# A change to a kernel

A Trainium2 kernel in raw Bass. Each change is traced through the code before it is run; then its result is given, and at the end why.

## The inputs

From the reference program:

~~~python
kernel_name = 'mk_conv_seq_d2_conv_nchw512_80eca2'
~~~

The reference program's inputs, by name, type and shape:

~~~text
x: float32 [8, 512, 32, 32]
L0_conv_Wq: float32 [512, 512]
L0_conv_bq: float32 [512]
L0_conv_Wk: float32 [512, 512]
L0_conv_bk: float32 [512]
L0_conv_Wv: float32 [512, 512]
L0_conv_bv: float32 [512]
L0_conv_Wo: float32 [512, 512]
L0_conv_bo: float32 [512]
L0_conv_gamma: float32 [512]
L0_conv_beta: float32 [512]
L1_conv_gamma: float32 [512]
L1_conv_beta: float32 [512]
L1_conv_w_qkv: float32 [1536, 512]
L1_conv_b_qkv: float32 [1536]
L1_conv_w_proj: float32 [512, 512]
L1_conv_b_proj: float32 [512]
~~~

## The kernel

This version passes the check below. Parts that the changes do not touch are left out, as marked.

~~~python
from contextlib import ExitStack
import numpy as np
import concourse.bass as bass
from concourse import mybir
F32 = mybir.dt.float32
F32R = mybir.dt.float32r
ALU = mybir.AluOpType
ACT = mybir.ActivationFunctionType
AX_X = mybir.AxisListType.X
B, C, N = 8, 512, 1024
P = 128
HEADS = 8
D = C // HEADS
CT = C // P
NT = N // P
HALF = 512
NH = N // HALF
GROUPS = 32
GC = C // GROUPS
EPS = 1e-5
XT_SLOTS = 4
SLOTS = 3
GRAN = 16
HI, LO = 0, 1
THREE = ((HI, HI), (HI, LO), (LO, HI))
class Arena:
    def __init__(self, tensor, size):
        self.tensor, self.size, self.at = tensor, size, 0
    def take(self, *shape):
        n = int(np.prod(shape))
        assert self.at + n <= self.size, (self.at, n, self.size)
        view = self.tensor[:, self.at:self.at + n]
        self.at += n
        if len(shape) > 1:
            names = "abcdef"[:len(shape)]
            view = view.rearrange(f"p ({' '.join(names)}) -> p {' '.join(names)}",
                                  **dict(zip(names[1:], shape[1:])))
        return view
def f(ap):
    return ap.bitcast(F32)
def build(nc, x, wq_t, wv_t, wk, wo_t, bq0, bv0, bk0, bo0, gamma0, beta0, gamma1, beta1, w1, bqkv1, bproj1, out):
    y_dram = nc.dram_tensor("y_dram", [B, C, N], F32).ap()
    xn_dram = nc.dram_tensor("xn_dram", [B, P, 2, CT, N], F32R).ap()
    w1_dram = nc.dram_tensor("w1_dram", [GRAN, P, 2, CT, P], F32R).ap()
    x_v = x.rearrange("b (j p) n -> b p j n", p=P)
    y_v = y_dram.rearrange("b (j p) n -> b p j n", p=P)
    out_v = out.rearrange("b (j p) n -> b p j n", p=P)
    def rows(w):
        return w.rearrange("(j p) m -> p j m", p=P)
    def column(v):
        return v.rearrange("(j p) -> p j", p=P)
    with ExitStack() as ctx:
        def sb(name, shape, dt):
            return ctx.enter_context(nc.sbuf_tensor(name, shape, dt))
        def sem(name):
            return ctx.enter_context(nc.semaphore(name))
        R_SIZE, A_SIZE = 265 * 128, 64 * 256
# ... lines 58 to 87 left out
        probs = a1.take(SLOTS, 2, N)
        res32 = probs[:, 0:2].rearrange("p a h n -> p (a h) n")
        res_end = f(xn[:, 0])
        hi_slot = probs[:, SLOTS - 1].bitcast(F32R)
        y_row = a1.take(N)
# ... lines 93 to 99 left out
        SMALL = 680
# ... lines 101 to 128 left out
        psum = [ctx.enter_context(nc.psum_tensor(f"psum{i}", [P, 2, HALF], F32)) for i in range(4)]
        def bank(i):
            return psum[i // 2][:, i % 2, :]
# ... lines 132 to 173 left out
        y_loaded = [sem("y_loaded0"), sem("y_loaded12"), sem("y_loaded3")]
        k_full = [sem("k_full0"), sem("k_full1")]
        k_free = [sem("k_free0"), sem("k_free1")]
        q_full = [sem("q_full0"), sem("q_full1")]
        q_free = [sem("q_free0"), sem("q_free1")]
        k_copied = sem("k_copied")
        k_step = sem("k_step")
        v_first_full, v_first_done = sem("v_first_full"), sem("v_first_done")
        sums_full, sums_copied = sem("sums_full"), sem("sums_copied")
        sums_inverted = sem("sums_inverted")
        quarters_inverted = sem("quarters_inverted")
        recip_spread = sem("recip_spread")
        turn_full, turn_read = sem("turn_full"), sem("turn_read")
        next_norm_ready = sem("next_norm_ready")
        xn_made = sem("xn_made")
        xn_hi_done = sem("xn_hi_done")
        xn_lo_done = sem("xn_lo_done")
        xn_split = sem("xn_split")
        xn_stored = [sem("xn_stored0"), sem("xn_stored1")]
        xn_loaded = sem("xn_loaded")
        work_full = sem("work_full")
        work_free = sem("work_free")
        qk_hi_done = sem("qk_hi_done")
        max_ready = sem("max_ready")
        max_reduced = sem("max_reduced")
        scores_full = sem("scores_full")
        probs_ready = sem("probs_ready")
        pv_done = sem("pv_done")
        sum_step = sem("sum_step")
        last_sums = sem("last_sums")
        end_added = sem("end_added")
        o_ready = sem("o_ready")
        o_normed = sem("o_normed")
        hid_hi_done = sem("hid_hi_done")
        hid_lo_done = sem("hid_lo_done")
        res_loaded = sem("res_loaded")
        res_scaled = sem("res_scaled")
        out_stored = [sem("out_stored0"), sem("out_stored1")]
        block = ctx.enter_context(nc.Block())
        def wide(v):
            return v.unsqueeze(2).to_broadcast([P, CT, B])
        def group(i):
            return bank(6 + i)[:, 0:CT * B].rearrange("p (j b) -> p j b", b=B)
        gn_root = root_tmp.rearrange("p (j b) -> p j b", b=B)
        T0, U0, A0, RING0 = NT, NT + CT, NT + 2 * CT, NT + 3 * CT
        G_S, T_S, U_S, A_S, SPLITS = NT, NT + CT, NT + 2 * CT, NT + 3 * CT, NT + 4 * CT
        G0 = [min(g, CT - 2) * P for g in range(CT)]
        AHEAD = 3
        U_STEPS = 5
        def ring_bank(t):
            return bank(4 + t % 4)
        def k_bank(half):
            return psum[2 * half][:, 1 - half]
        def max_copy(k):
            return mx[:, k % NH * HALF:(k % NH + 1) * HALF]
        def q_bank(half):
            return psum[3 - half][:, half]
        PAIRS = CT
        QK, MAXES = 2 * NH, NT * NH
        COPIED = tuple(range(3, MAXES - 2, 2))
        Q_OF, K_OF = 0, 1
        QK_ORDER = ((K_OF, 0), (K_OF, 1), (Q_OF, 0), (Q_OF, 1))
        K_STEPS, K_COPIES = 2, 3
        WORK0 = 2 * MAXES
        NEXT = 2 * MAXES
        WORK = PAIRS * NEXT + NT + CT * NH
        assert WORK % 2 == 0 and WORK0 % 2 == 0
        def qk_used(b, p):
            return (b * PAIRS + p + 2) * QK
        def proj_used(b, t, last):
            before = (PAIRS - 1) * NEXT if last else PAIRS * NEXT + NT
            return b * WORK + (WORK0 + before + t)
        FIRST_MADE = NH * CT
        STORED = CT // 2 * 2 * 16
        ONE = 1
        ADDS = 2 * (NT - 1) - 1
        QUARTER = D // 2
        SPREAD = 2 * NH * 2 * 16
        def spreads(b, p):
            return b * PAIRS + p
        NORMED0 = HID0 = ONE + NH
        def slot_row(i):
            return i - SLOTS if i >= SLOTS else NT - SLOTS + (i - NT) % SLOTS
        def proj_tiles(last):
            if last:
                return [(o, half) for half in range(NH) for o in range(CT)]
            return [(o, half) for o in range(CT) for half in range(NH)]
        def end_bank(t):
            i = t % 6
            return (psum[3], psum[0], psum[2])[i // 2][:, i % 2]
        SCALE = 1.0 / float(np.sqrt(D))
        LAST_SUMS = ONE + (B * PAIRS - 1) * ADDS
        class Tally:
            def __init__(self):
                self.base, self.n, self.started = 0, 0, False
            def start(self, b):
                self.base, self.n, self.started = b * WORK, WORK0, True
            def next(self):
                self.n += 1
                return self.base + self.n, bank(6 + self.n % 2)
            def next_pair(self):
                self.n += 2
                return self.base + self.n
            def pair(self, m):
                return self.base + self.n + 2 * (m + 1)
            def skip(self, pairs):
                self.n += 2 * pairs
            def upto(self, n=0):
                return self.base + self.n - n
        def mirror(part, i):
            n = CT - 1 - i
            of = bank(part)[:, 0:n * P].rearrange("p (g c) -> p g c", c=P)
            return gs[:, part, i + 1:CT, i * P:(i + 1) * P], of
        @block.sync
        def _(sp):
# ... lines 289 to 304 left out
            def store_y(b):
                for h in range(NH):
                    sp.wait_ge(y_ready, b * NH * CT + (h + 1) * CT)
                    sp.dma_start(y_v[b, :, :, h * HALF:(h + 1) * HALF], y32[:, h]).then_inc(y_stored[h], 16)
            def x_free(b):
                sp.wait_ge(x_lo_done, (b + 1) * CT)
                sp.wait_ge(ring_full, b * RING0 + NT)
# ... lines 312 to 318 left out
            for h in range(NH):
                sp.wait_ge(y_stored[h], 16 * (B - 1))
            sp.dma_start(y_first, y_v[0]).then_inc(y_first_loaded, 16)
            sp.wait_ge(m_full, B * CT)
            sp.wait_ge(gran_stored, GRAN * 16)
            def pieces(first, n):
                return f(w1_dram[first:first + n].rearrange("g p a j m -> p g (a j m)"))
            def load_stream(slot, first):
                sp.dma_start(f(w_s[:, slot].rearrange("p g a j m -> p g (a j m)")), pieces(first, 2)).then_inc(ws_loaded[slot], 16)
            def load_y(tb, first=False):
                if not first:
                    sp.wait_ge(xn_stored[1], (tb - 1) * STORED)
                sp.dma_start(y_row, y_v[tb, :, 0]).then_inc(y_loaded[0], 16)
            load_stream(1, 0)
            sp.dma_start(f(w_v1.rearrange("p g a j m -> p g (a j m)")), pieces(3 * CT, CT)).then_inc(wv1_loaded, 16)
            load_stream(0, 2)
            store_y(B - 1)
            for h in range(NH):
                sp.wait_ge(y_stored[h], 16 * B)
            for half in out_stored:
                sp.sem_inc(half, ONE)
            sp.sem_inc(recip_spread, ONE)
            def spread(b, p, rows=range(2)):
                sp.wait_ge(quarters_inverted, (spreads(b, p) + 1) * CT)
                sp.wait_ge(o_normed, NORMED0 + (b * PAIRS + p) * NH)
                for k in range(2 * NH):
                    for r in rows:
                        at = k // NH * D + r * QUARTER
                        sp.dma_start(recip[at:at + QUARTER, k % NH], sums4[k * QUARTER:(k + 1) * QUARTER]).then_inc(recip_spread, 16)
            load_y(1, True)
            sp.wait_ge(qk_hi_done, QK)
            load_stream(1, 4)
            def batch1(b, last, stage):
                sp.wait_ge(qk_hi_done, qk_used(b, 0))
                load_stream(0, 6)
                sp.wait_ge(qk_hi_done, qk_used(b, 1))
                load_stream(1, 10 if last else 0)
                if stage:
                    load_y(b + 2)
                spread(b, 0)
                sp.wait_ge(qk_hi_done, qk_used(b, 2))
                load_stream(0, 8)
                if last:
                    sp.dma_start(res_end, y_v[b]).then_inc(res_loaded, 16)
                else:
                    for half in xn_stored:
                        sp.wait_ge(half, (b + 1) * STORED)
                    sp.dma_start(f(xn), f(xn_dram[b + 1])).then_inc(xn_loaded, 16)
                spread(b, 1)
                if not last:
                    sp.wait_ge(qk_hi_done, qk_used(b, 3))
                    load_stream(1, 10)
                spread(b, 2)
                if last:
                    for t, (o, half) in enumerate(proj_tiles(last)):
                        cols = slice(half * HALF, (half + 1) * HALF)
                        sp.wait_ge(work_free, proj_used(b, t + 1, last))
                        sp.dma_start(out_v[b, :, o, cols], res32[:, o, cols]).then_inc(out_stored[o // 2], 16)
                else:
                    sp.wait_ge(sums_full, ONE + (b + 1) * PAIRS)
                    sp.dma_start(res32, y_v[b]).then_inc(res_loaded, 16)
                    spread(b, PAIRS - 1, (1,))
                    for o in range(CT):
                        sp.wait_ge(work_free, proj_used(b, proj_tiles(last).index((o, NH - 1)) + 1, last))
                        sp.dma_start(out_v[b, :, o], res32[:, o]).then_inc(out_stored[o // 2], 16)
                        if o % 2:
                            load_stream(o // 2, 2 + o // 2 * 2)
            with sp.Fori(0, B - 2) as b:
                batch1(b, False, True)
            batch1(B - 2, False, False)
            batch1(B - 1, True, False)
            for half in out_stored:
                sp.wait_ge(half, ONE + (B + 1) * CT // 2 * 16)
        @block.gpsimd
        def _(pool):
            pool.memset(eye_wide, 0.0).then_inc(pool_step, 1)
            pool.memset(eye, 0.0).then_inc(pool_step, 1)
            pool.memset(mask[:, :], 0.0).then_inc(pool_step, 1)
            pool.memset(group_avg, 1.0 / GC).then_inc(pool_step, 1)
            pool.memset(ones64, 1.0).then_inc(pool_step, 1)
            pool.memset(f(ms), 0.0).then_inc(pool_step, 1)
            pool.memset(f(u3), 0.0).then_inc(pool_step, 1)
            pool.wait_ge(pool_step, 7)
            mid = eye_wide[:, C - P:C]
            pool.affine_select(out=mid, in_=mid, compare_op=ALU.not_equal, fill=1.0, base=0,
                               pattern=[[-1, P]], channel_multiplier=1).then_inc(pool_step, 1)
            pool.wait_ge(pool_step, 8)
            pool.affine_select(out=eye, in_=eye, compare_op=ALU.not_equal, fill=1.0, base=0,
                               pattern=[[-1, P]], channel_multiplier=1).then_inc(pool_step, 1)
            for h in range(2):
                pool.wait_ge(pool_step, 9 + h)
                pool.affine_select(out=mask[D * h:D * h + 32, :], in_=mask[D * h:D * h + 32, :],
                                   compare_op=ALU.not_equal, fill=-1.0, base=0,
                                   pattern=[[-1, NT]], channel_multiplier=1).then_inc(pool_step, 1)
            blocks = group_avg.rearrange("p (g c) -> p g c", c=GC)
            pool.wait_ge(pool_step, 11)
            pool.affine_select(out=blocks, in_=blocks, compare_op=ALU.is_ge, fill=0.0, base=0,
                               pattern=[[-GC, P // GC], [0, GC]], channel_multiplier=1).then_inc(pool_step, 1)
# ... lines 417 to 433 left out
            def split_rows(tb):
                pool.dma_start(p_sum, y_v[tb, :, 1:3]).then_inc(y_loaded[1], 16)
                for j in range(CT):
                    pool.wait_ge(xn_hi_done, FIRST_MADE + (tb - 1) * CT + j + 1)
                    pool.tensor_tensor(raw[j].bitcast(F32R), raw[j], f(hi_slot[:, j % 2]), ALU.subtract).then_inc(xn_split, 1)
                    pool.wait_ge(xn_split, (tb - 1) * CT + j + 1)
                    pool.dma_start(f(xn_dram[tb, :, HI, j]), f(hi_slot[:, j % 2])).then_inc(xn_stored[j % 2], 16)
                    pool.dma_start(f(xn_dram[tb, :, LO, j]), raw[j]).then_inc(xn_stored[j % 2], 16)
                    if j == 0:
                        pool.wait_ge(xn_stored[0], (tb - 1) * STORED + STORED // 2)
                        pool.dma_start(y_row, y_v[tb, :, 3]).then_inc(y_loaded[2], 16)
            pool.wait_ge(norm_ready, 1)
            split_rows(1)
            def batch1(b, last, stage):
                for half in xn_stored:
                    pool.wait_ge(half, (b if last else b + 1) * STORED)
                for p in range(PAIRS):
                    last_pair = last and p == PAIRS - 1
                    pairs = b * PAIRS + p
                    for i in range(1, NT):
                        for half in range(1 if last_pair or i == NT - 1 else NH):
                            cols = slice(half * HALF, (half + 1) * HALF)
                            if i == 1 and half == 0 and not last_pair:
                                pool.wait_ge(sums_full, ONE + pairs)
                            pool.wait_ge(probs_ready, ONE + pairs * 2 * NT + 2 * i + half + 1)
# ... lines 459 to 465 left out
            with pool.Fori(0, B - 2) as b:
                batch1(b, False, True)
            batch1(B - 2, False, False)
            batch1(B - 1, True, False)
        @block.scalar
        def _(act):
            def hi(to, of):
                act.activation(to, of, ACT.Copy).then_inc(hi_done, 1)
            def w_hi(w):
                act.wait_ge(w_loaded[w % 2], 16 * (w // 2 + 1))
                act.activation((w_v, w_q, w_o, w_k)[w][:, HI], w32[:, w % 2], ACT.Copy).then_inc(w_hi_done, 1)
            def xt_hi(b, n, first=False):
                act.wait_ge(ring_full, b * RING0 + n + 1)
                if not first or n >= XT_SLOTS:
                    act.wait_ge(xt_used, b * NT + n - XT_SLOTS + 1)
                hi(xt[:, n % XT_SLOTS, HI], ring_bank(n))
            def batch(b, first, last):
                for n in range(0 if first else AHEAD, NT):
                    xt_hi(b, n, first)
                    if 3 <= n < 3 + CT:
                        if n == 3:
                            for h in range(NH):
                                act.wait_ge(x_loaded[h], b * 16 + 16)
                            if not first:
                                act.wait_ge(y_full, b * NH * CT)
                        act.activation(xs[:, HI, n - 3], x32[:, n - 3], ACT.Copy).then_inc(x_hi_done, 1)
# ... lines 492 to 520 left out
                for h in range(NH):
                    act.wait_ge(y_stored[h], b * 16)
                    act.wait_ge(y_counted, b * NH * CT)
                    for o in range(CT):
                        act.wait_ge(y_full, b * NH * CT + h * CT + o + 1)
                        act.activation(y32[:, h, o], bank(o), ACT.Identity, bias=c_vec[:, o:o + 1]).then_inc(y_ready, 1)
                    if h == 0 and not last:
                        for n in range(AHEAD):
                            xt_hi(b + 1, n)
            batch(0, True, False)
            with act.Fori(1, B - 1) as b:
                batch(b, False, False)
            batch(B - 1, False, True)
            work = Tally()
            def norm_first(u):
                j, half = u % CT, u // CT
                cols = slice(half * HALF, (half + 1) * HALF)
                act.activation(xn[:, HI, j, cols], y_first[:, j, cols], ACT.Identity, scale=xn_scale[:, j, 0:1],
                               bias=xn_bias[:, j, 0:1]).then_inc(xn_hi_done, 1)
            def norm_row(tb, j, scale, bias):
                made = FIRST_MADE + (tb - 1) * CT + j + 1
                act.wait_ge(y_loaded[(0, 1, 1, 2)[j]], tb * 16)
                act.activation(raw[j], raw[j], ACT.Identity, scale=scale, bias=bias).then_inc(xn_made, 1)
                act.wait_ge(xn_made, made)
                if j >= 2:
                    act.wait_ge(xn_stored[j % 2], (tb - 1) * STORED + STORED // 2)
                act.activation(hi_slot[:, j % 2], raw[j], ACT.Copy).then_inc(xn_hi_done, 1)
            def q_hi(pair, par, i, made):
                half = QK_ORDER[i][1]
                act.wait_ge(q_full[half], made + 1)
                act.activation(q_hl[:, par, HI, half * HALF:(half + 1) * HALF], q_bank(half), ACT.Identity,
                               bias=bqkv_c[:, pair:pair + 1]).then_inc(qk_hi_done, 1)
            def k_copies(pair, i, made):
                half = QK_ORDER[i][1]
                ps = k_bank(half)
                act.wait_ge(k_full[half], made + 1)
                act.activation(k_hi[half], ps, ACT.Identity,
                               bias=bqkv_c[:, CT + pair:CT + pair + 1]).then_inc(qk_hi_done, 1)
                if half == 0:
                    if not isinstance(made, int):
                        act.wait_ge(k_free[1], made)
                    act.activation(k_raw[:, 0:P], ps[:, 0:P], ACT.Identity, scale=0.0, bias=nbk_c[:, pair:pair + 1])
                else:
                    act.wait_ge(k_free[0], made + 1)
                    act.wait_ge(k_copied, made * K_COPIES + 1)
                    act.activation(k_raw[:, 0:P], k_raw[:, HALF:HALF + P], ACT.Copy).then_inc(k_copied, 1)
                    act.wait_ge(k_copied, made * K_COPIES + 2)
                act.activation(k_raw[:, P:P + HALF], ps, ACT.Copy).then_inc(k_copied, 1)
            def qk_hi(pair, par, i, made):
                if QK_ORDER[i][0] == K_OF:
                    k_copies(pair, i, made)
                else:
                    q_hi(pair, par, i, made)
            def copy_sums(b, p, of):
                pairs = b * PAIRS + p
                act.wait_ge(sums_full, ONE + pairs + 1)
                act.wait_ge(recip_spread, ONE + spreads(b, p) * SPREAD)
                act.activation(sums4, of, ACT.Copy).then_inc(sums_copied, 1)
            def spread_last(b):
                p = PAIRS - 1
                act.wait_ge(quarters_inverted, (spreads(b, p) + 1) * CT)
                act.wait_ge(o_normed, NORMED0 + (b * PAIRS + p) * NH)
                for k in range(2 * NH):
                    at = k // NH * D
                    act.dma_start(recip[at:at + QUARTER, k % NH], sums4[k * QUARTER:(k + 1) * QUARTER]).then_inc(recip_spread, 16)
            def scale_res(b, o, res):
                if o == 0:
                    act.wait_ge(res_loaded, (b + 1) * 16)
                act.activation(res32[:, o], res[:, o], ACT.Identity, scale=bn_scale[:, o:o + 1],
                               bias=res_bias[:, o:o + 1]).then_inc(res_scaled, 1)
            def copy_max(pairs, m):
                k = COPIED.index(m)
                act.wait_ge(work_full, work.pair(m))
                act.wait_ge(max_reduced, NH + pairs * len(COPIED) + k - 1)
                act.activation(max_copy(k), psum[3][:, 1], ACT.Copy).then_inc(work_free, 1)
            def hid_hi(b, pair, h):
                cols = slice(h * HALF, (h + 1) * HALF)
                act.wait_ge(o_normed, NORMED0 + b * PAIRS * NH + pair * NH + h + 1)
                act.activation(hid[:, HI, pair, cols], o32s[:, pair % 2, cols], ACT.Identity,
                               bias=bqkv_c[:, 2 * CT + pair:2 * CT + pair + 1]).then_inc(hid_hi_done, 1)
            act.wait_ge(stats_ready, CT * (B + 1))
            act.activation(bn_scale, bn_mv[:, :, 1], ACT.Sqrt, bias=eps_c).then_inc(root_ready, 1)
            act.wait_ge(gn_averaged, 2)
            act.activation(gn_root, group(1), ACT.Sqrt, bias=eps_c).then_inc(root_ready, 1)
            act.activation(unused, eye[:, 0:CT], ACT.Exp)
            act.sem_inc(probs_ready, ONE)
            act.sem_inc(o_ready, ONE)
            act.sem_inc(sums_copied, ONE)
            act.wait_ge(norm_ready, 1)
            act.wait_ge(y_first_loaded, 16)
            for u in range(FIRST_MADE):
                norm_first(u)
            for i in range(QK):
                qk_hi(0, 0, i, 0)
            for i in range(NT):
                act.wait_ge(v_first_full, i + 1)
                act.activation(v_t[:, i], bank(i % CT), ACT.Copy).then_inc(v_first_done, 1)
                if i % 2:
                    norm_row(1, i // 2, xn_scale[:, i // 2, 1:2], xn_bias[:, i // 2, 1:2])
            def batch1(b, last, stage):
                work.start(b)
                for p in range(PAIRS):
                    more = p < PAIRS - 1 or not last
                    par, pairs = (p + 1) % 2, b * PAIRS + p
                    for i in range(QK):
# ... lines 626 to 630 left out
                    for i in range(NT):
# ... lines 632 to 660 left out
                                    act.wait_ge((sum_step, last_sums)[half], (LAST_SUMS, 0)[half] + max(before, 1))
                            act.activation(probs[:, i % SLOTS, :, cols], psum[half][:, :, :], ACT.Exp,
                                           scale=SCALE).then_inc(probs_ready, 1)
                        if p and more and i == 0:
                            copy_sums(b, p - 1, psum[2][:, 0])
                        if not more:
                            if i == 0:
                                for h in range(NH):
                                    hid_hi(b, p - 2, h)
                            if i == 2:
                                copy_sums(b, p - 1, psum[3][:, 0])
                            if i == NT - 1:
                                for h in range(NH):
                                    hid_hi(b, p - 1, h)
                    if more:
                        work.skip(MAXES)
                    act.wait_ge(hid_lo_done, ONE + pairs * NH)
                    act.wait_ge(pv_done, ONE + (pairs + 1) * NT)
                    act.activation(o32s[:, p % 2], psum[2][:, :, :].rearrange("p a n -> p (a n)"), ACT.Copy).then_inc(o_ready, 1)
                if not last:
                    for h in range(NH):
                        if h == 1:
                            copy_sums(b, PAIRS - 1, psum[1][:, 0])
                        hid_hi(b, PAIRS - 2, h)
                def norm_rows(js):
                    for j in js:
                        norm_row(b + 2, j, next_norm[:, 0, j:j + 1], next_norm[:, 1, j:j + 1])
                if stage:
                    act.wait_ge(sum_step, ONE + (b * PAIRS + PAIRS - 1) * ADDS + 2 * (2 * SLOTS - 1))
                    act.wait_ge(next_norm_ready, 2 * b + 2)
                    norm_rows(range(1))
                if last:
                    act.wait_ge(sum_step, LAST_SUMS + NT - 1)
                    act.wait_ge(last_sums, NT - 1)
                    for o in range(CT):
                        scale_res(b, o, res_end)
                else:
                    spread_last(b)
                for h in range(NH):
                    hid_hi(b, PAIRS - 1, h)
                if not last:
                    for o in range(CT):
                        scale_res(b, o, res32)
                if stage:
                    norm_rows(range(1, CT))
            with nc.Fori(0, B - 2, engines=[act.engine], hint_back_edge=True) as b:
                batch1(b, False, True)
            batch1(B - 2, False, False)
            batch1(B - 1, True, False)
        @block.vector
        def _(dve):
            def split_w(w):
                to = (w_v, w_q, w_o, w_k)[w]
                dve.wait_ge(w_hi_done, w + 1)
                dve.tensor_tensor(to[:, LO], w32[:, w % 2], f(to[:, HI]), ALU.subtract).then_inc(w_lo_done, 1)
            def split_last(js):
                dve.wait_ge(w_hi_done, 4)
                for j in js:
                    dve.tensor_tensor(w_k[:, LO, j], w32[:, 1, j], f(w_k[:, HI, j]), ALU.subtract).then_inc(w_lo_done, 1)
            dve.wait_ge(consts_ready, 1)
            FIRST, STEPS = 4, 1
            def lo(to, of, hi_part):
                dve.tensor_tensor(to, of, f(hi_part), ALU.subtract).then_inc(lo_done, 1)
            def xt_lo(b, n):
                dve.wait_ge(hi_done, b * SPLITS + n + 1)
                to = xt[:, n % XT_SLOTS]
                lo(to[:, LO], ring_bank(n), to[:, HI])
            steps = FIRST + B * STEPS
            def then(ins):
                nonlocal steps
                steps += 1
                ins.then_inc(dve_step, 1)
                dve.wait_ge(dve_step, steps)
            def channel_stats(j):
                dve.wait_ge(y_counted, B * NH * CT - CT + j + 1)
                dve.bn_aggr(bn_mv[:, j], stats[:, j].rearrange("p a k -> p (a k)")).then_inc(stats_ready, 1)
                dve.bn_aggr(mean_var[:, j, B - 1], stats[:, j, (B - 1) * NH:B * NH].rearrange("p a k -> p (a k)")).then_inc(stats_ready, 1)
                dve.wait_ge(stats_ready, CT * (B - 1) + 2 * (j + 1))
                then(dve.tensor_scalar(centred[:, j], mean_var[:, j, :, 0], bn_mv[:, j, 0:1], None, ALU.subtract))
            def batch_stats(b):
                for j in range(CT):
                    dve.bn_aggr(mean_var[:, j, b], stats[:, j, b * NH:(b + 1) * NH].rearrange("p a k -> p (a k)")).then_inc(stats_ready, 1)
            def batch(b, first, last):
# ... lines 744 to 778 left out
                def t_lo(o):
                    dve.wait_ge(hi_done, b * SPLITS + T_S + o + 1)
                    lo(ts[:, LO, o], stage32[:, o % 2], ts[:, HI, o])
                for o in range(CT):
                    dve.wait_ge(ring_full, b * RING0 + T0 + o + 1)
                    if not first or o >= 2:
                        dve.wait_ge(lo_done, b * SPLITS + (T_S + o - 1 if o >= 2 else 0))
                    dve.scalar_tensor_tensor(out=stage32[:, o % 2], in0=bias_rows[:, 1], scalar=s_col[:, o:o + 1],
# ... lines 787 to 819 left out
                def a_lo(g):
                    dve.wait_ge(hi_done, b * SPLITS + A_S + g + 1)
                    lo(a_s[:, LO, g], stage32[:, g % 2], a_s[:, HI, g])
# ... lines 823 to 840 left out
                for h in range(NH):
                    for o in range(CT):
                        dve.wait_ge(y_ready, b * NH * CT + h * CT + o + 1)
                        if first or last:
                            to = stats[:, o, b * NH + h, :]
                        else:
                            to = stats[:, o, bass.ds(b * NH + h, 1), :].rearrange("p a k -> p (a k)")
                        dve.bn_stats(to, y32[:, h, o]).then_inc(y_counted, 1)
                        if last and h == 1:
# ... lines 850 to 853 left out
                            else:
                                channel_stats(o - 1)
                    if h == 0 and not last:
                        for n in range(AHEAD):
                            xt_lo(b + 1, n)
            batch(0, True, False)
            with dve.Fori(1, B - 1) as b:
                batch(b, False, False)
            batch(B - 1, False, True)
            def inverse_root(root, v, tmp):
                then(dve.reciprocal(root, root))
                then(dve.tensor_tensor(tmp, root, root, ALU.mult))
                then(dve.scalar_tensor_tensor(out=tmp, in0=v, scalar=EPS, in1=tmp, op0=ALU.add, op1=ALU.mult))
                then(dve.tensor_scalar(tmp, tmp, -0.5, 1.5, ALU.mult, ALU.add))
                then(dve.tensor_tensor(root, root, tmp, ALU.mult))
# ... lines 869 to 895 left out
            def q_lo(pair, par, i, made):
                half = QK_ORDER[i][1]
                cols = slice(half * HALF, (half + 1) * HALF)
                dve.wait_ge(qk_hi_done, made * QK + i + 1)
                dve.scalar_tensor_tensor(out=q_hl[:, par, LO, cols], in0=q_bank(half), scalar=bqkv_c[:, pair:pair + 1],
                                         in1=f(q_hl[:, par, HI, cols]), op0=ALU.add,
                                         op1=ALU.subtract).then_inc(q_free[half], 1)
            def k_steps(par, i, made):
                half = QK_ORDER[i][1]
                ps, old = k_bank(half), k_raw[:, 0:HALF]
                cols = slice(half * HALF, (half + 1) * HALF)
                hi, lo = k_hl[:, par, HI, cols], k_hl[:, par, LO, cols]
                count = (made * NH + half) * K_STEPS
                dve.wait_ge(k_copied, made * K_COPIES + 1 + 2 * half)
                dve.tensor_tensor(hi, ps, old, ALU.subtract).then_inc(k_step, 1)
                dve.wait_ge(k_step, count + 1)
                dve.tensor_tensor(old, old, f(hi), ALU.add).then_inc(k_step, 1)
                dve.wait_ge(k_step, count + 2)
                dve.tensor_tensor(lo, ps, old, ALU.subtract).then_inc(k_free[half], 1)
            def qk_lo(pair, par, i, made):
                if QK_ORDER[i][0] == K_OF:
                    k_steps(par, i, made)
                else:
                    q_lo(pair, par, i, made)
            def max_tile(m, of=psum[3]):
                half, tile = m // NT, m % NT
                dve.wait_ge(work_full, work.pair(m))
                dve.reduce_max(max2[:, :, tile, half], of[:, :, :], AX_X).then_inc(work_free, 2)
            def first_head_max(m):
                half, tile = m // NT, m % NT
                dve.wait_ge(work_full, work.pair(m))
                dve.reduce_max(max2[:, 0, tile, half:half + 1], psum[3][:, 0], AX_X).then_inc(work_free, 1)
            def copied_max(m):
                half, tile = m // NT, m % NT
                dve.wait_ge(work_free, work.pair(m))
                dve.reduce_max(max2[:, 1, tile, half:half + 1], f(max_copy(COPIED.index(m))), AX_X).then_inc(max_reduced, 1)
            def max_join(copied):
                work.skip(MAXES)
                dve.wait_ge(work_free, work.upto())
                dve.wait_ge(max_reduced, copied)
                dve.reduce_max(max_cols[:, :, 0:NT], max2, AX_X).then_inc(max_ready, 1)
            def max_rows(pairs):
                dve.wait_ge(turn_full, pairs + 1)
                dve.wait_ge(scores_full, pairs * 2 * NT)
                dve.tensor_tensor(mx.rearrange("p (j t) -> p j t", j=NT), psum[0][:, 0, 0:P].unsqueeze(1).to_broadcast([P, NT, P]),
                                  mask[:, :].unsqueeze(2).to_broadcast([P, NT, P]), ALU.mult).then_inc(turn_read, 1)
            def v_tile(b, i):
                n, ps = work.next()
                dve.wait_ge(work_full, n)
                if i == 0:
                    dve.wait_ge(pv_done, ONE + b * PAIRS * NT)
                dve.tensor_copy(v_t[:, i], ps).then_inc(work_free, 1)
            def invert_sums(b, p, first, n):
                pairs = b * PAIRS + p
                if first == 0:
                    dve.wait_ge(sums_copied, ONE + pairs + 1)
                for piece in range(first, first + n):
                    part = sums4[:, piece * P:(piece + 1) * P]
                    dve.reciprocal(part, part).then_inc(quarters_inverted, 1)
            def invert_last(h):
                pairs = (B - 1) * PAIRS + PAIRS - 1
                if h == 0:
                    dve.wait_ge(sums_full, ONE + pairs + 1)
                    dve.wait_ge(o_normed, NORMED0 + pairs * NH)
                dve.reciprocal(recip[:, h], psum[1][:, h]).then_inc(sums_inverted, 1)
            def normalise(b, p, h, end=False):
                pairs = b * PAIRS + p
                cols = slice(h * HALF, (h + 1) * HALF)
                if h == 0:
                    dve.wait_ge(o_ready, ONE + pairs + 1)
                if end:
                    dve.wait_ge(sums_inverted, h + 1)
                elif h == 0:
                    dve.wait_ge(recip_spread, ONE + (spreads(b, p) + 1) * SPREAD)
                o32 = o32s[:, p % 2, cols]
                dve.tensor_tensor(o32, o32, recip[:, h], ALU.mult).then_inc(o_normed, 1)
            def add_last(i, pairs):
                if i == 1:
                    dve.wait_ge(sums_full, ONE + pairs)
                dve.wait_ge(probs_ready, ONE + pairs * 2 * NT + 2 * i + 2)
                if i > 1:
                    dve.wait_ge(last_sums, i - 1)
                cols = slice(HALF, N)
                dve.tensor_tensor(p_sum[:, :, cols], probs[:, 0, :, cols] if i == 1 else p_sum[:, :, cols],
                                  probs[:, i % SLOTS, :, cols], ALU.add).then_inc(last_sums, 1)
            def end_add(pairs):
                cols = slice(HALF, N)
                dve.wait_ge(probs_ready, ONE + (pairs + 1) * 2 * NT)
                dve.wait_ge(sum_step, ONE + pairs * ADDS + ADDS - 1)
                dve.tensor_tensor(p_sum[:, :, cols], p_sum[:, :, cols], probs[:, (NT - 1) % SLOTS, :, cols],
                                  ALU.add).then_inc(end_added, 1)
            def hid_lo(b, pair, h):
                cols = slice(h * HALF, (h + 1) * HALF)
                dve.wait_ge(hid_hi_done, b * PAIRS * NH + pair * NH + h + 1)
                dve.scalar_tensor_tensor(out=hid[:, LO, pair, cols], in0=o32s[:, pair % 2, cols],
                                         scalar=bqkv_c[:, 2 * CT + pair:2 * CT + pair + 1],
                                         in1=f(hid[:, HI, pair, cols]), op0=ALU.add, op1=ALU.subtract).then_inc(hid_lo_done, 1)
# ... lines 993 to 1017 left out
            def batch1(b, last, stage):
                work.start(b)
                for p in range(PAIRS):
                    more = p < PAIRS - 1 or not last
                    par, pairs = (p + 1) % 2, b * PAIRS + p
                    def next_qk(i):
                        if more:
                            qk_lo((p + 1) % PAIRS, par, i, pairs + 1)
                    max_rows(pairs)
                    next_qk(0)
                    if p >= 2:
                        for h in range(NH):
                            normalise(b, p - 2, h)
                    if not more:
                        end_add(pairs - 1)
                    next_qk(1)
# ... lines 1034 to 1041 left out
                    if more:
# ... lines 1043 to 1054 left out
                        max_join(NH + (pairs + 1) * len(COPIED))
                        if p < PAIRS - 2 or not last:
                            end_add(pairs)
                    else:
# ... lines 1059 to 1067 left out
                if last:
                    for h in range(NH):
                        invert_last(h)
                        normalise(b, PAIRS - 1, h, True)
                        hid_lo(b, PAIRS - 1, h)
                else:
# ... lines 1074 to 1088 left out
                for t, (o, half) in enumerate(proj_tiles(last)):
# ... lines 1090 to 1094 left out
                    dve.wait_ge(res_scaled, b * CT + o + 1)
                    dve.tensor_tensor(res32[:, o, cols], ps, res32[:, o, cols], ALU.add).then_inc(work_free, 1)
            with nc.Fori(0, B - 2, engines=[dve.engine], hint_back_edge=True) as b:
                batch1(b, False, True)
            batch1(B - 2, False, False)
            batch1(B - 1, True, False)
        @block.tensor
        def _(pe):
            def product(to, pairs):
                for i, (w, m) in enumerate(pairs):
                    last = pe.matmul(to, w, m, start=(i == 0), stop=(i == len(pairs) - 1))
                return last
            def transpose_x(b, n, first=False):
                if n % (NT // NH) == 0:
                    pe.wait_ge(x_loaded[n // (NT // NH)], b * 16 + 16)
                if n >= 4 or not first:
                    pe.wait_ge(lo_done, b * SPLITS + n - 3)
                for j in range(CT):
                    last = pe.transpose(ring_bank(n)[:, j * P:(j + 1) * P], x32[:, j, n * P:(n + 1) * P], eye)
                last.then_inc(ring_full, 1)
            def four_tiles(to, split0, bank_free, stationary, moving, done, weights=0):
                def step(o, j):
                    for i, (w, m) in enumerate(THREE):
                        last = pe.matmul(to(o), stationary(w, j, o), moving(m, j), start=(j == 0 and i == 0),
                                         stop=(j == CT - 1 and i == 2))
                    return last
# ... lines 1121 to 1132 left out
            def batch(b, first, last_batch):
                def gram(n):
                    pe.wait_ge(lo_done, b * SPLITS + n + 1)
                    for g in range(CT):
                        if n == 0 and not first:
                            pe.wait_ge(y_ready, b * NH * CT - CT + g + 1)
                        for i, (w, m) in enumerate(THREE):
# ... lines 1140 to 1157 left out
                def transpose_g(part, i):
                    to = mirror(part, i)[1]
                    for k in range(i + 1, CT):
                        last = pe.transpose(to[:, k - i - 1], f(gs[:, part, i, k * P:(k + 1) * P]), eye)
                    return last
                def t_product(o, j):
                    for i, (w, m) in enumerate(THREE):
                        last = pe.matmul(ring_bank(T0 + o), gs[:, w, j, o * P:(o + 1) * P], w_v[:, m, j],
                                         start=(j == 0 and i == 0), stop=(j == CT - 1 and i == 2))
                    return last
# ... lines 1168 to 1193 left out
                for o in range(CT):
                    pe.wait_ge(lo_done, b * SPLITS + T_S + o + 1)
                    for g in range(CT):
# ... lines 1197 to 1204 left out
                        if o == CT - 1:
                            pe.matmul(bank(g)[:, 0:P], u3[:, part], bq3[:, part],
                                      start=False, stop=True).then_inc(m_full, 1)
                for g in range(CT):
                    pe.wait_ge(m_split, b * 2 * CT + 2 * g + 2)
# ... lines 1210 to 1219 left out
                for o in range(CT):
                    last = pe.matmul(bank(3)[:, 2 * o:2 * o + 2], row2[0:2, o * P:(o + 1) * P], ones64[0:2, 0:2],
                                     start=True, stop=True)
                last.then_inc(c_full, 1)
                def c_read(o):
                    if o == 3:
                        pe.wait_ge(c_ready, b + 1)
                four_tiles(bank, b * SPLITS + A_S, c_read, lambda w, j, o: a_s[:, w, j, o * P:(o + 1) * P],
                           lambda m, j: xs[:, m, j, 0:HALF], y_full)
                if not last_batch:
                    for n in range(AHEAD):
                        transpose_x(b + 1, n)
# ... lines 1232 to 1235 left out
            pe.wait_ge(consts_ready, 1)
            batch(0, True, False)
            with pe.Fori(1, B - 1) as b:
                batch(b, False, False)
            batch(B - 1, False, True)
            for i, of in enumerate((x1_mean, gn_in)):
                pe.wait_ge(gn_moved, i + 1)
                pe.matmul(bank(6 + i)[:, 0:CT * B], group_avg, of.rearrange("p j b -> p (j b)"),
                          start=True, stop=True).then_inc(gn_averaged, 1)
            work = Tally()
            def next_tile():
                n, ps = work.next()
                if work.started or work.n > 2:
                    pe.wait_ge(work_free, n - 2)
                return ps
            def qk_tile(slot, i, before=lambda j: None):
                of, half = QK_ORDER[i]
                cols = slice(half * HALF, (half + 1) * HALF)
                to = (q_bank, k_bank)[of](half)
                for j in range(CT):
                    before(j)
                    for k, (w, m) in enumerate(THREE):
                        last = pe.matmul(to, w_s[:, slot, of, w, j], xn[:, m, j, cols], start=(j == 0 and k == 0),
                                         stop=(j == CT - 1 and k == 2))
                last.then_inc((q_full, k_full)[of][half], 1)
            def max_tile(par, m, to=psum[3], ahead=2):
                half, tile = m // NT, m % NT
                n = work.next_pair()
                if work.started or 2 * m >= ahead:
                    pe.wait_ge(work_free, n - ahead)
                for h in range(2):
                    rows_ = slice(h * D, (h + 1) * D)
                    last = pe.matmul(to[:, h], q_hl[rows_, par, HI, tile * P:(tile + 1) * P],
                                     k_hi[half][rows_, :], start=True, stop=True)
                last.then_inc(work_full, 2)
            def max_turn(pairs):
                pe.wait_ge(max_ready, pairs + 1)
                pe.transpose(psum[0][:, 0, 0:P], max_cols.rearrange("p h t -> p (h t)"), eye).then_inc(turn_full, 1)
            def v_tile(i):
                product(next_tile(), [(xn[:, m, j, i * P:(i + 1) * P], w_v1[:, :, w, j])
                                      for j in range(CT) for w, m in THREE]).then_inc(work_full, 1)
# ... lines 1277 to 1309 left out
            def sums(pairs, quarters=None, last=False):
# ... lines 1311 to 1318 left out
                for k in range(2 * NH):
                    h, half = k // NH, k % NH
                    to = psum[1][h * D:(h + 1) * D, half] if wide else quarters[k * QUARTER:(k + 1) * QUARTER]
                    of = end_sum[:, h] if last and half == 0 else p_sum[:, h, half * HALF:(half + 1) * HALF]
                    done = pe.matmul(to, ones64[:, 0:D if wide else QUARTER], of, start=True, stop=True)
                done.then_inc(sums_full, 1)
            pe.sem_inc(pv_done, ONE)
# ... lines 1326 to 1354 left out
            def batch1(b, last):
                work.start(b)
                loads = b * ((PAIRS + 2) // 2)
                for p in range(PAIRS):
                    more = p < PAIRS - 1 or not last
                    par, pairs = p % 2, b * PAIRS + p
                    def next_qk(i):
                        if more:
                            if i == 0:
                                slot = p % 2
                                pe.wait_ge(ws_loaded[slot], (loads + p // 2 + 1 + slot) * 16)
                                if p == PAIRS - 1:
                                    pe.wait_ge(xn_loaded, (b + 1) * 16)
                            if i == 1:
                                pe.wait_ge(o_ready, ONE + pairs)
                            if i == 2:
                                pe.wait_ge(work_free, work.upto())
                            qk_tile(p % 2, i)
                    made = [0]
                    def next_max():
                        m = made[0]
                        made[0] += 1
                        if more:
                            if m == 0:
                                pe.wait_ge(qk_hi_done, (pairs + 2) * QK - 1)
                                pe.wait_ge(q_free[0], pairs + 2)
                            if m == 1:
                                pe.wait_ge(qk_hi_done, (pairs + 2) * QK)
                            max_tile(1 - par, m)
                    if p:
                        next_qk(0)
                    max_turn(pairs)
                    if not p:
                        next_qk(0)
                    next_qk(1)
# ... lines 1390 to 1392 left out
                    for i in range(NT):
                        scores(pairs, par, i, more)
                        if p and more and i == 0:
                            pe.wait_ge(k_free[1], pairs + 2)
                            sums(pairs - 1, psum[2][:, 0])
                        if not more and i == 2:
                            sums(pairs - 1, psum[3][:, 0])
                        next_max()
# ... lines 1401 to 1405 left out
                def proj_steps(to, o, half, js, before_last=lambda: None):
                    cols = slice(half * HALF, (half + 1) * HALF)
                    slot, piece = o // 2, o % 2
                    for j in js:
                        if j == CT - 1:
                            before_last()
                        for k, (w, m) in enumerate(THREE):
                            done = pe.matmul(to, w_s[:, slot, piece, w, j], hid[:, m, j, cols], start=(j == 0 and k == 0),
                                             stop=(j == CT - 1 and k == 2))
                    return done
                def hid_made(pairs, half):
                    pe.wait_ge(hid_lo_done, HID0 + (b * PAIRS + pairs) * NH - (NH - 1 - half))
                tiles = proj_tiles(last)
                if last:
# ... lines 1420 to 1424 left out
                    for t in range(CT):
                        work.next()
                        proj_steps(end_bank(t), *tiles[t], range(CT - 2))
                        if t == 0:
                            sums(b * PAIRS + PAIRS - 1, last=True)
                    hid_made(PAIRS - 1, NH - 1)
                    for t in range(CT):
# ... lines 1432 to 1445 left out
                else:
# ... lines 1447 to 1450 left out
                    for o, half in tiles:
                        if o == 0:
                            hid_made(PAIRS - 1, half)
                        if half == 0 and o % 2 == 0:
                            pe.wait_ge(ws_loaded[o // 2], (loads + 3 + o // 2) * 16)
                        proj_steps(next_tile(), o, half, range(CT), lambda: o or hid_made(PAIRS, half)).then_inc(work_full, 1)
            with nc.Fori(0, B - 1, engines=[pe.engine], hint_back_edge=True) as b:
                batch1(b, False)
            batch1(B - 1, True)
def kernel(**inputs):
    import numpy as _np
# ... lines 1462 to 1480 left out
    for name, v in host.items():
        v = _np.ascontiguousarray(v)
        arrays[name] = v
        args.append(nc.dram_tensor(name, v.shape, _mybir.dt.from_np(v.dtype), kind="ExternalInput").ap())
    args.append(nc.dram_tensor("out", (B, C, N), F32, kind="ExternalOutput").ap())
# ... lines 1486 to 1489 left out
~~~

## The check

Each version is built for the chip and then run in the instruction-level simulator with its race detector on. The run must end, and the outputs must be finite and agree with the reference within bounds. A version can fail by a data race, a semaphore race, a deadlock, NaN or inf, wrong values, a read of memory that it has not written, or a refusal by the build. The simulator fills memory that was never written with NaN and refuses most reads of bytes that still belong to an earlier tile. The race detector takes semaphore waits and drains, with what follows from them, as order. Queue order serves between TensorE's matmuls and transposes, except in the row-tile case below; on another engine it does not order a compute instruction's write after an earlier compute instruction's read, whatever the distance. It also counts as data races, when nothing orders them, two engines on one PSUM bank and 32-partition quadrant, reads included; two matmuls from different row tiles of one tiling mode into one bank and quadrant; and two Pool instructions in which different Q7 cores both read or both write the same 16 partitions, the cores being counted from each operand's start partition. A wait on an engine's compute instruction covers its earlier compute instructions. Most reads of SBUF or PSUM bytes last written under another tensor's name are refused, padding included.

## Change 1, to the kernel above

~~~diff
--- before.py
+++ after.py
@@ -376,8 +376,9 @@
                         sp.dma_start(out_v[b, :, o, cols], res32[:, o, cols]).then_inc(out_stored[o // 2], 16)
                 else:
                     sp.wait_ge(sums_full, ONE + (b + 1) * PAIRS)
-                    sp.dma_start(res32, y_v[b]).then_inc(res_loaded, 16)
                     spread(b, PAIRS - 1, (1,))
+                    for o in range(0, CT, 2):
+                        sp.dma_start(res32[:, o:o + 2], y_v[b, :, o:o + 2]).then_inc(res_loaded, 16)
                     for o in range(CT):
                         sp.wait_ge(work_free, proj_used(b, proj_tiles(last).index((o, NH - 1)) + 1, last))
                         sp.dma_start(out_v[b, :, o], res32[:, o]).then_inc(out_stored[o // 2], 16)
@@ -583,9 +584,9 @@
                 for k in range(2 * NH):
                     at = k // NH * D
                     act.dma_start(recip[at:at + QUARTER, k % NH], sums4[k * QUARTER:(k + 1) * QUARTER]).then_inc(recip_spread, 16)
-            def scale_res(b, o, res):
-                if o == 0:
-                    act.wait_ge(res_loaded, (b + 1) * 16)
+            def scale_res(b, o, res, last=False):
+                if o == 0 or (o == 2 and not last):
+                    act.wait_ge(res_loaded, (b * 2 + o // 2 + 1) * 16)
                 act.activation(res32[:, o], res[:, o], ACT.Identity, scale=bn_scale[:, o:o + 1],
                                bias=res_bias[:, o:o + 1]).then_inc(res_scaled, 1)
             def copy_max(pairs, m):
@@ -693,7 +694,7 @@
                     act.wait_ge(sum_step, LAST_SUMS + NT - 1)
                     act.wait_ge(last_sums, NT - 1)
                     for o in range(CT):
-                        scale_res(b, o, res_end)
+                        scale_res(b, o, res_end, True)
                 else:
                     spread_last(b)
                 for h in range(NH):
~~~

### Trace

1. Diff, hunk by hunk.
 - SP `batch1`, not-last branch: the single load of `res32` from `y_v[b]` goes. `spread(b, PAIRS - 1, (1,))` now comes first, followed by two loads of `res32[:, 0:2]` and `res32[:, 2:4]`, each adding 16 to `res_loaded`.
 - ACT `scale_res`: new flag `last`. It waits at o == 0, and also at o == 2 when not last, for `(b * 2 + o // 2 + 1) * 16`.
 - ACT last branch: passes `True`, reading `res_end`.

2. Operands. CT = 4, so `range(0, CT, 2)` gives o = 0 and 2. The destination is [128, 2, 1024] fp32 in SBUF and the source is [128, 2, 1024] in DRAM, same dtype and partitions from dim 0. Together they cover all four rows of `res32`, under the same tensor as before. No space changes.

3. Does the moved spread deadlock? `spread(b, 3, (1,))` waits for `quarters_inverted` at `(4b+4)*4` and `o_normed` at `NORMED0 + (4b+3)*2`. The first needs `copy_sums(b, 3, ...)` on ACT, which precedes `spread_last` and every `scale_res`. The second covers pairs before pair 3. ACT's `spread_last` has the same two waits and also sits before `scale_res`. Neither count depends on `res_loaded`. Some of DVE's lines (1074 to 1088) are left out, but the printed `res_scaled` wait sits after them, in the projection loop. No cycle appears in the printed lines.

4. Does the later load overwrite live probabilities? `res32` is `probs[:, 0:2]`. `sp.wait_ge(sums_full, ONE + (b + 1) * PAIRS)` still stands ahead of the loads, and the loads only moved later on SP. The guard that protected the whole region therefore protects both halves. Output stores follow `work_free`, which depends on DVE adds after `res_scaled`, hence after the loads if the load waits hold.

5. Counts over the batches.
 - b = 0: loads bring 16 + 16 = 32; waits are 16 at o = 0 and 32 at o = 2.
 - b = 3: base 96; waits 112 and 128.
 - b = 6: base 192; waits 208 and 224.
 - b = 7: one `res_end` load brings 240; the wait is (14 + 0 + 1)*16 = 240, and `last=True` suppresses the o == 2 wait.
 The totals match, so no wait is starved.

6. Can the first wait of a batch be met by the wrong increments? In b = 0 SP issues load A (`res32[:, 0:2]`) and load B (`res32[:, 2:4]`) with no wait between them, both adding to `res_loaded`. ACT then waits for 16. The Trainium skill's DMA page states that a DMA's 16 is the sum of separate +1 writes by engines that finish independently, that completion is not FIFO per issuing engine, and that two in-flight DMAs on one semaphore let a wait pass before the earlier has landed. With 128 partitions k = 16, so 8 increments from A and 8 from B reach 16, as would B's whole 16.
 Does anything force A to finish before B is issued? The only SP statements between them are the loop step; neither `wait_ge` nor a drain stands there. Does ACT hold off by another route? `spread_last` and `hid_hi` wait for `quarters_inverted`, `o_normed` and nothing that follows from `res_loaded`. Nothing closes this question: the wait at 16 is ambiguous.

7. What follows from it: `act.activation(res32[:, o], res[:, o], ...)` for o = 0 and 1 reads and rewrites rows that A may still be writing. This is also a possible data race, but it is a consequence of the ambiguous wait. The wait at 32 is exact, because both loads are needed for it.

8. Contrast within the printed code. `xn_stored[j % 2]` has two DMAs in flight, yet its half wait is for 32, which is both of row j = 0, and the DMAs of j = 2 come after ACT's `hi_slot` write, which follows that wait. `y_loaded` has three semaphores for three loads. `recip_spread` waits for all of `SPREAD`. None of these waits for one of two concurrent loads, as the new o == 0 wait does.

9. Between batches: B of b must land before ACT's o == 2 wait passes, and the next batch's loads come after `sums_full` of later pairs, whose scores depend on ACT's later exponentials. Batch 7's `res_end` load waits for its `qk_hi_done`, also later on ACT. The ambiguity is confined to each pair of loads, starting at b = 0.

10. Weighing: shapes, totals, overwrite guard and progress hold. The fault present on every schedule is that the wait at `(2b + 1) * 16` can be met by increments of either load. The data race on `res32[:, 0:2]` derives from it. The forecast is a semaphore race on `res_loaded` in batch 0.

Verdict before the run: it fails with a semaphore race (chance of passing: 6 in 100).

### Result

The version failed with a semaphore race.

~~~text
SemaphoreRace: Activation (I-2725) waits for semaphore $192 res_loaded >= 16, which can be met by SP (I-254) (incremented it to 16) and also by SP (I-259) (incremented it to 32): on hardware the wait may pass after either.
~~~

## Trying a fix

Step 6 found this fault: Activation's I-2725 waits for `res_loaded` >= 16, and SP's two unordered loads, I-254 and I-259, both feed that semaphore (to 16 and 32). Each half needs its own semaphore, with the wait naming the half it reads.

~~~diff
--- before.py
+++ after.py
@@ -207,5 +207,5 @@
         hid_hi_done = sem("hid_hi_done")
         hid_lo_done = sem("hid_lo_done")
-        res_loaded = sem("res_loaded")
+        res_loaded = [sem("res_loaded0"), sem("res_loaded1")]
         res_scaled = sem("res_scaled")
         out_stored = [sem("out_stored0"), sem("out_stored1")]
@@ -360,5 +360,5 @@
                 load_stream(0, 8)
                 if last:
-                    sp.dma_start(res_end, y_v[b]).then_inc(res_loaded, 16)
+                    sp.dma_start(res_end, y_v[b]).then_inc(res_loaded[0], 16)
                 else:
                     for half in xn_stored:
@@ -379,5 +379,5 @@
                     spread(b, PAIRS - 1, (1,))
                     for o in range(0, CT, 2):
-                        sp.dma_start(res32[:, o:o + 2], y_v[b, :, o:o + 2]).then_inc(res_loaded, 16)
+                        sp.dma_start(res32[:, o:o + 2], y_v[b, :, o:o + 2]).then_inc(res_loaded[o // 2], 16)
                     for o in range(CT):
                         sp.wait_ge(work_free, proj_used(b, proj_tiles(last).index((o, NH - 1)) + 1, last))
@@ -587,5 +587,5 @@
             def scale_res(b, o, res, last=False):
                 if o == 0 or (o == 2 and not last):
-                    act.wait_ge(res_loaded, (b * 2 + o // 2 + 1) * 16)
+                    act.wait_ge(res_loaded[o // 2], (b + 1) * 16)
                 act.activation(res32[:, o], res[:, o], ACT.Identity, scale=bn_scale[:, o:o + 1],
                                bias=res_bias[:, o:o + 1]).then_inc(res_scaled, 1)
~~~

Each half's semaphore gains 16 per batch, so the wait for `(b + 1) * 16` counts only its own loads. In batch 7 `res_end` brings `res_loaded[0]` to 128, the count awaited. The next batch's loads follow later work of ACT, hence these waits. One more semaphore is needed, likely still available. The remaining risk is a second fault around the moved spread in left-out lines, which seems small. Chance of passing: 90 in 100.

The patched version passed the check.

The run confirms that `res_loaded` as a pair ends the race and that the semaphore count builds; it was not run on a chip. The patch cures the fault, adds no wait, and keeps the split load and the moved `spread`, at the price of one more semaphore. The forecast's "gains 16 per batch" is false for batch 7, where only `res_loaded[0]` does. Its "Each half needs its own semaphore" is too strict: on one shared semaphore, a single wait at `o == 0` for the total of both loads would also be exact. That one more semaphore is available and that the left-out lines hide no second fault were guesses before the run.

## Why change 1 failed

A wait for at least a count proves that a DMA has landed only if no increment outside that count can stand in for one of the DMA's own. An increment ordered after the wait, or after the increments that the wait counts, cannot. The rule rests on the check's message and on the Trainium skill's DMA page, cited in the trace. Before the change a single load per batch fed `res_loaded`, and the next one followed ACT's wait.

A chip could be harmed too (not run): ACT could scale stale rows 0 or 1, or the late DMA could overwrite scaled ones.

The trace in hindsight. The forecast of a semaphore race in batch 0 was right. Step 6 decided it; step 5's totals recount correctly but bear only on starvation. The data race on `res32[:, 0:2]` in step 7 is a consequence that the message does not report; the patched version does not have it, because `res_loaded[0]` belongs to the load of that half. Step 3 rested partly on left-out DVE lines for progress, and said so; the patched version keeps the same moved `spread` and ends.

To carry over. When one DMA is split into several that are in flight together, check each wait for only part of their total: on a shared semaphore, a partial count does not tell which transfer has landed. Matching totals per batch show only that no wait starves.
